# A change to a kernel

A Trainium2 kernel in raw Bass for eight cores. Each change is traced through the code before it is run; then its result is given, and at the end why.

## The inputs

The reference program's inputs, by name, type and shape, before any split over the cores:

~~~text
x: float32 [1, 96, 512, 512]
L0_conv_qkv_w: float32 [288, 96]
L0_conv_qkv_b: float32 [288]
L0_conv_dw_w: float32 [288, 1, 3, 3]
L0_conv_dw_b: float32 [288]
L0_conv_proj_w: float32 [96, 96]
L0_conv_proj_b: float32 [96]
L0_conv_temperature: float32 [6, 1, 1]
L0_conv_rel_bias_table: float32 [225, 6]
L0_ffn_W1: float32 [384, 96]
L0_ffn_b1: float32 [384]
L0_ffn_W2: float32 [96, 384]
L0_ffn_b2: float32 [96]
~~~

## The kernel

This version passes the check below. Parts that the changes do not touch are left out, as marked.

~~~python
import concourse.bass as bass
from concourse import mybir
from contextlib import ExitStack
FP32, FP16, FP8 = mybir.dt.float32, mybir.dt.float16, mybir.dt.float8e5
ALU, ACT, AX = mybir.AluOpType, mybir.ActivationFunctionType, mybir.AxisListType
CORES = 8
WS = 8
NP = WS * WS
NW = 8
PX = NW * NP
NQ = PX // 128
STEPS = (0, -1, 1)
XB = 4
CB = 2
OB = 2
def qkv_row_order(C, PC):
    rows = [range(0, C), range(2 * C, 2 * C + PC), range(C, 2 * C), range(2 * C + PC, 2 * C + 2 * PC),
            range(2 * C + 2 * PC, 3 * C)]
    return [i for r in rows for i in r]
def metaformer_block_kernel(nc, x_chan, x_pix, conv_rows, dw_taps, matrices, rel_table, out):
    N, C = x_chan.shape[0], x_chan.shape[1]
    HEADS = rel_table.shape[0]
    HD = C // HEADS
    PAIRS = HEADS // 2
    PC = 2 * HD
    KA = C + 1
    CONV = 3 * C
    WIDE = 2 * 128
    DY = 3 * CONV
    E = 128 - C
    KR = 3 * E + 6
    MT = (matrices.shape[1] - 128 - NW // 2 * PC - 7 - NP - C) // (1 + 128 + C)
    HID = MT * 128
    SIDE = 2 * WS - 1
    REL_RUN = (WS - 1) * SIDE + WS
    TILE_M = [C + PC, C + PC, PC]
    ctx = ExitStack()
    with ctx:
        ctx.enter_context(nc.allow_non_contiguous_dma(reason="small weights and the bias table"))
        def sb(name, shape, dt=FP32):
            return ctx.enter_context(nc.sbuf_tensor(name, shape, dt))
        def sem(name):
            return ctx.enter_context(nc.semaphore(name))
        mats = sb("mats", [128, matrices.shape[1]])
        at = 0
        def part(rows, cols):
            nonlocal at
            at += cols
            return mats[0:rows, at - cols:at]
        ident = part(128, 128)
        head_mask = part(C, NW // 2 * PC)
        row_parity, col_parity = part(C, 2), part(128, 2)
        edge_rows = part(128, NP)[3 * E:KR, :]
        proj_bias, temp_col, b2_col, b1_col = part(C, 1), part(C, 1), part(C, 1), part(128, MT)
        projT, w1_f = part(C, C), part(C, HID)
        w2_f = part(128, MT * C)
        eps = sb("eps", [128, 2, NQ])
        rows = sb("rows", [128, 3, C + 11])
        dw_all = sb("dw_all", [KA, 3, DY])
        row_max = sb("row_max", [128, 3, 3])
        row_scale = sb("row_scale", [128, 3])
        row_inv = sb("row_inv", [128, 3])
        unscale = sb("unscale", [128, 3])
        w_scaled = sb("w_scaled", [128, 3, KA])
        b_scaled = sb("b_scaled", [128, 3, KA])
        wT = sb("wT", [KA, CONV])
        folded = sb("folded", [KA, 3, DY])
        fold_hi = sb("fold_hi", [KA, 3, DY], FP16)
        fold_lo = sb("fold_lo", [KA, 3, DY], FP16)
        conv_a = sb("conv_a", [128, 3, DY], FP16)
        conv_b = sb("conv_b", [128, 3, DY], FP16)
        conv_r = sb("conv_r", [KR, DY], FP16)
        w1T = sb("w1T", [C, HID], FP8)
        w2T = sb("w2T", [128, MT * C], FP8)
        b1_q, b2_q = sb("b1_q", [128, MT], FP8), sb("b2_q", [C, 1], FP8)
        b1_f, b2_f = sb("b1_f", [128, MT]), sb("b2_f", [C, 1])
        rel_rows = sb("rel_rows", [128, HEADS, WS * SIDE])
        rel_max = sb("rel_max", [128, HEADS])
        rel_shift = sb("rel_shift", [128, HEADS, NP])
        rel_exp = sb("rel_exp", [128, HEADS, NP])
        rel_bias = rel_rows[:, :, :].rearrange("p r (a b) -> p r a b", b=SIDE)[:, :, ::-1, WS - 1::-1]
        xc = sb("xc", [C, CB, PX])
        xp = sb("xp", [128, XB, NQ, C])
        ln_st, ln_mv = sb("ln_st", [128, 2, NQ, 6]), sb("ln_mv", [128, 2, NQ, 2])
        ln_var, ln_log, ln_y, ln_ta, ln_tb, ln_r, ln_nb = (
            sb(f"ln_{n}", [128, 2, NQ]) for n in ("var", "log", "y", "ta", "tb", "r", "nb"))
        xn = [sb("xn1", [128, NQ, C]), sb("xn2", [128, NQ, C], FP8)]
        ident_q = sb("ident_q", [128, 128], FP8)
        x1_pix = sb("x1_pix", [128, NQ, C])
        xa = sb("xa", [128, 2, PX], FP16)
        xb = sb("xb", [128, 2, PX], FP16)
        xr = sb("xr", [KR, 2, PX], FP16)
        qv_sb = sb("qv_sb", [C + PC, 2, PX])
        kv_sb = sb("kv_sb", [C + PC, 2, PX])
        v2_sb = sb("v2_sb", [NW // 2 * PC, 2, 2 * NP])
        v_sb = sb("v_sb", [C, 2, PX])
        qk_sq = sb("qk_sq", [C, 2, PX])
        qk_ss = sb("qk_ss", [C, 2, NW])
        qk_cl = sb("qk_cl", [C, 2, NW])
        qk_ln = sb("qk_ln", [C, 2, NW])
        qk_y = sb("qk_y", [C, 2, NW])
        qk_ta = sb("qk_ta", [C, 2, NW])
        qk_tb = sb("qk_tb", [C, 2, NW])
        qk_r = sb("qk_r", [C, 2, NW])
        qn = sb("qn", [C, 2, PX])
        kn = sb("kn", [C, PX])
        kx = sb("kx", [C, 2, NW, 2, NP])
        qT = sb("qT", [128, NW // 2, C])
        kT = sb("kT", [128, NW // 2, C])
        p_sp = sb("p_sp", [128, 2, PAIRS, NW // 2, 2, NP])
        z_sp = sb("z_sp", [128, PAIRS, NW // 2, 2])
        rz_sp = sb("rz_sp", [128, NW // 2, PAIRS, 2])
        vn = sb("vn", [128, NW // 2, C])
        g_ch = sb("g_ch", [C, NW, PC])
        gm_ch = sb("gm_ch", [C, NW])
        gs_ch = sb("gs_ch", [C, NW, PC])
        e_ch = sb("e_ch", [C, NW, PC])
        z_ch = sb("z_ch", [C, NW])
        rz_ch = sb("rz_ch", [C, NW])
        a_ch = sb("a_ch", [C, NW, PC])
        aT_ch = sb("aT_ch", [C, 2, NW, PC])
        u_sb = sb("u_sb", [C, PX])
        att_sb = sb("att_sb", [C, PX])
        x1 = sb("x1", [C, 2, PX])
        x2q = sb("x2q", [C, PX], FP8)
        h16 = sb("h16", [128, MT, PX], FP16)
        hb16 = sb("hb16", [128, MT, PX], FP16)
        hq = sb("hq", [128, MT, PX], FP8)
        f16 = sb("f16", [C, PX], FP16)
        fb16 = sb("fb16", [C, PX], FP16)
        o_sb = sb("o_sb", [C, OB, PX])
        conv_ps = [ctx.enter_context(nc.psum_tensor(f"conv_ps{j}", [128, PX], FP32)) for j in range(3)]
        turn_ps = ctx.enter_context(nc.psum_tensor("turn_ps", [128, 2, 512], FP32))
        wide_ps = ctx.enter_context(nc.psum_tensor("wide_ps", [128, 3, 512], FP32))
# ... lines 135 to 146 left out
        names = ("cva cvb cvc qv kv v2 qsq ksq qss kss qkcl qkln qky qkta qktb qkr qn kn "
                 "tq tk qT kT sp p_sp z_sp rz_sp gps g_ch gm_ch gs_ch "
                 "pb e_ch z_ch rz_ch a_ch aT_ch vps vn ups u0 u1 attps att_sb yps x1 x2ps x2q hps h16 hb16 hq fps f16 "
                 "fb16 out xps1 xh_hi xh_lo xT2 xs2").split()
        names += "st1 st2 mv1 mv2 lnvar lnlog lny lnta lntb lnr lnnb xn1 xn2".split()
        done = {n: sem("s_" + n) for n in names}
        def after(eng, name, unit, per=1):
            if 0 <= unit < N:
                eng.wait_ge(done[name], (unit + 1) * per)
        def after_latest(eng, *steps):
            for step in steps:
                if 0 <= step[1] < N:
                    return after(eng, *step)
        def live(unit):
            return 0 <= unit < N
        LAG = 5
        def after_set(eng, name, u):
            eng.wait_ge(done[name], u + 1)
        def sides(u):
            return slice(0 if live(u) else 1, 2 if live(u - LAG) else 1)
        PARTS = [STEPS[i] + 1 for i in range(3)]
        UPPER_MOVES = 2
        MOVES = 8
        BIAS_MOVES = 3
        THIRDS = 5
        PARTED = HEADS
        def parted(eng, unit):
            if 0 <= unit < N:
                eng.wait_ge(s_kx[unit % 2], 16 * PARTED * (unit // 2 + 1))
        V_PARTS = 2 + NW // 2
        def gathered(eng, unit):
            if 0 <= unit < N:
                eng.wait_ge(s_v[unit % 2], 16 * V_PARTS * (unit // 2 + 1))
        ROW = WS * 2
        def by_pair(ap):
            return ap.rearrange("p (i r m) -> p i r m", r=WS, m=ROW)
        def unpaired(ap):
            return ap.rearrange("p (i n h) -> p i h n", n=NP, h=2)
        def both_heads():
            return wide_ps[0:C, 0:2, :].rearrange("p h (i a n) -> p (h i) a n", a=2, n=NP)
        def by_half(ap):
            return ap.rearrange("p (i h n) -> p i h n", n=NP, h=2)
        def per_window(ap):
            return ap.rearrange("p (w n) -> p w n", n=NP)
        SLOTS = range(-5, N - 3)
        LAST_SLOTS = range(N - 3, N + 2)
        def units(t):
            return t + 5, t + 4, t + 3, t + 2, t + 1, t, t - 1, t - 2
        def last_units(t):
            return units(t)[3:]
        FILLS = 5
        PREPS = 6
        TURNS = 6
        block = ctx.enter_context(nc.Block())
        @block.sync
        def _(sp):
            def load_pix(u):
                if live(u):
                    after(sp, "xn1", u - XB, NQ)
                    sp.dma_start(xp[:, u % XB, :, :], x_pix[u]).then_inc(s_xp[u % XB], 16)
            def load_chan(u):
                if live(u):
                    after(sp, "x1", u - CB)
                    sp.dma_start(xc[:, u % CB, :], x_chan[u]).then_inc(s_xc[u % CB], 16)
            def part_heads(n):
                after(sp, "kn", n)
                after(sp, "sp", n - 2, PAIRS)
                for h in range(HEADS):
                    rows_h = slice(h * HD, (h + 1) * HD)
                    sp.dma_start(kx[rows_h, n % 2, :, h % 2, :], per_window(kn[rows_h, :])).then_inc(s_kx[n % 2], 16)
            def gather_v(n):
                after(sp, "qv", n)
                after(sp, "v2", n)
                after(sp, "kv", n)
                after(sp, "vps", n - 2)
                side = n % 2
                sp.dma_start(v_sb[0:PC, side, :], qv_sb[C:C + PC, side, :]).then_inc(s_v[side], 16)
                for i in range(NW // 2):
                    sp.dma_start(v_sb[2 * PC:C, side, i * 2 * NP:(i + 1) * 2 * NP],
                                 v2_sb[i * PC:(i + 1) * PC, side, :]).then_inc(s_v[side], 16)
                sp.dma_start(v_sb[PC:2 * PC, side, :], kv_sb[C:C + PC, side, :]).then_inc(s_v[side], 16)
            def move_thirds(a):
                after(sp, "xh_hi", a)
                side = a % 2
                sp.dma_start(xa[C:128, side, :], xa[E:2 * E, side, :]).then_inc(s_thirds[side], 16)
                sp.dma_start(xb[C:128, side, :], xa[0:E, side, :]).then_inc(s_thirds[side], 16)
                for dy in STEPS:
                    r0, r1 = max(0, -dy), WS - max(0, dy)
                    sp.dma_start(by_pair(xr[(dy + 1) * E:(dy + 2) * E, side, :])[:, :, r0:r1, :],
                                 by_pair(xa[2 * E:C, side, :])[:, :, r0 + dy:r1 + dy, :]).then_inc(s_thirds[side], 16)
# ... lines 237 to 280 left out
        def _(act):
            act.dma_start(mats[:, :], matrices).then_inc(s_mats, 16)
            nc.scalar.preload_act_table_set("natural_log_exp_and_others")
            for half in range(2):
                for rn in range(WS):
                    p0 = half * NP + rn * WS
                    act.dma_start(
                        rel_rows[p0:p0 + WS, :, 0:REL_RUN],
                        bass.AP(rel_table.tensor, rn * SIDE,
                                [[1, WS], [SIDE * SIDE, HEADS], [1, REL_RUN]])).then_inc(s_rel, 16)
            def normalise(g):
                after_set(act, "lnnb", g + LAG)
                after(act, "x2ps", g - 1)
                for j in range(NQ):
                    nc.scalar.activation(xn[1][:, j, :], x1_pix[:, j, :], ACT.Identity, bias=ln_nb[:, 1, j:j + 1],
                                         scale=ln_r[:, 1, j:j + 1], saturate=False).then_inc(done["xn2"], 1)
            def guess(u):
                i = sides(u)
                after_set(act, "lnvar", u)
                nc.scalar.activation(ln_log[:, i, :], ln_var[:, i, :], ACT.Ln).then_inc(done["lnlog"], 1)
                after_set(act, "lnlog", u)
                nc.scalar.activation(ln_y[:, i, :], ln_log[:, i, :], ACT.Exp, scale=-0.5).then_inc(done["lny"], 1)
            act.wait_ge(s_turned, TURNS)
            nc.scalar.activation(wT[:, :], turn_ps[0:KA, 0, 0:CONV], ACT.Copy).then_inc(s_wT, 1)
            act.wait_ge(s_fill, FILLS)
            guess(0)
            for i, dy in enumerate(PARTS):
                act.wait_ge(s_fold, i + 1)
                nc.scalar.activation(fold_hi[:, dy, :], folded[:, dy, :], ACT.Copy).then_inc(s_hi, 1)
            def evacuate(u, j, dst, name):
                gathered(act, u - 2)
                nc.scalar.activation(by_half(dst[:, u % 2, :]), unpaired(conv_ps[j][:, :]), ACT.Copy,
                                     scale=unscale[:, j:j + 1]).then_inc(done[name], 1)
            def square(u, j, sq_name, sum_name):
                after(act, sum_name, u - 1)
                nc.scalar.activation(qk_sq[:, j, :], conv_ps[j][0:C, :], ACT.Square,
                                     scale=unscale[0:C, j:j + 1]).then_inc(done[sq_name], 1)
            def evacuate_v2(c):
                after(act, "cvc", c)
                gathered(act, c - 2)
                nc.scalar.activation(v2_sb[:, c % 2, :].rearrange("p (h n) -> p h n", h=2),
                                     conv_ps[2][:, 0:2 * NP].rearrange("p (n h) -> p h n", h=2), ACT.Copy,
                                     scale=unscale[:, 2:3]).then_inc(done["v2"], 1)
            def spatial_exp(s, r):
                act.wait_ge(done["sp"], s * PAIRS + r + 1)
                nc.scalar.activation(p_sp[:, s % 2, r, :, :, :].rearrange("p w a n -> p (w a n)"), wide_ps[:, r, :],
                                     ACT.Exp).then_inc(done["p_sp"], 1)
            def weighted_v(m):
                after(act, "ups", m)
                nc.scalar.activation(per_window(u_sb), both_heads()[:, :, 0, :], ACT.Copy, scale=row_parity[:, 0:1])\
                   .then_inc(done["u0"], 1)
            def guess_norms(n):
                after(act, "qkcl", n)
                nc.scalar.activation(qk_ln[:, :, :], qk_cl[:, :, :], ACT.Ln).then_inc(done["qkln"], 1)
                after(act, "qkln", n)
                nc.scalar.activation(qk_y[:, :, :], qk_ln[:, :, :], ACT.Exp, scale=-0.5)\
                  .then_inc(done["qky"], 1)
            def spatial_exps(s):
                after(act, "ups", s - 2)
                after(act, "z_sp", s - 2)
                for r in range(PAIRS):
                    spatial_exp(s, r)
            def channel_exp(s):
                after(act, "gs_ch", s)
                nc.scalar.activation(e_ch[:, :, :], gs_ch[:, :, :], ACT.Exp).then_inc(done["e_ch"], 1)
            def attended(m):
                after(act, "attps", m)
                nc.scalar.activation(att_sb[:, :], conv_ps[2][0:C, :], ACT.Copy).then_inc(done["att_sb"], 1)
            def eight_bits(g, bank):
                after(act, "x2ps", g)
                nc.scalar.activation(x2q[:, :], conv_ps[bank][0:C, :], ACT.Copy, saturate=False)\
                  .then_inc(done["x2q"], 1)
            def hidden_sums(g):
                after(act, "hps", g)
                nc.scalar.activation(h16[:, :, :], wide_ps[:, :, :], ACT.Copy).then_inc(done["h16"], 1)
            def turned_qk(n):
                after(act, "tq", n)
                nc.scalar.activation(qT[:, :, :].rearrange("p a c -> p (a c)"), turn_ps[:, 0, 0:NQ * C],
                                     ACT.Copy).then_inc(done["qT"], 1)
                after(act, "tk", n)
                nc.scalar.activation(kT[:, :, :].rearrange("p a c -> p (a c)"), turn_ps[:, 1, 0:NQ * C],
                                     ACT.Copy).then_inc(done["kT"], 1)
            def hidden_bits(g):
                after(act, "hb16", g, MT)
                nc.scalar.activation(hq[:, :, :], hb16[:, :, :], ACT.Copy, saturate=False)\
                  .then_inc(done["hq"], 1)
            def attended_pixels(m):
                after(act, "xT2", m)
                nc.scalar.activation(x1_pix[:, :, :].rearrange("p j c -> p (j c)"), conv_ps[2][:, 0:NQ * C],
                                     ACT.Copy).then_inc(done["xs2"], 1)
            def network_sums(g, bank):
                after(act, "fps", g)
                after(act, "fb16", g - 1)
                nc.scalar.activation(f16[:, :], bank[0:C, :], ACT.Copy).then_inc(done["f16"], 1)
            for t in SLOTS:
                b, a, c, n, s, m, g, f = units(t)
                if live(n):
                    after(act, "cvb", n)
                    evacuate(n, 1, kv_sb, "kv")
                    square(n, 1, "ksq", "kss")
                if live(c):
                    evacuate_v2(c)
                if live(g):
                    normalise(g)
                if live(n):
                    guess_norms(n)
                if live(f):
                    network_sums(f, wide_ps[:, 2, :])
                if live(m):
                    weighted_v(m)
                if live(g):
                    eight_bits(g, 2)
                if live(a):
                    after(act, "xps1", a)
                    nc.scalar.activation(xa[0:C, a % 2, :], conv_ps[1][0:C, :], ACT.Copy)\
                      .then_inc(done["xh_hi"], 1)
                if a == 0:
                    act.wait_ge(s_lo, 3)
                    for dy in range(3):
                        act.dma_start(conv_r[3 * E + 3 + dy:3 * E + 4 + dy, :], fold_lo[C:KA, dy, :])\
                           .then_inc(s_bias, 16)
                if live(c):
                    after(act, "cva", c)
                    evacuate(c, 0, qv_sb, "qv")
                    square(c, 0, "qsq", "qss")
                if live(m):
                    attended(m)
                if live(s):
                    spatial_exps(s)
                    channel_exp(s)
# ... lines 411 to 423 left out
            for t in LAST_SLOTS:
# ... lines 425 to 432 left out
                if live(f):
                    network_sums(f, conv_ps[0])
                if live(n):
                    guess_norms(n)
# ... lines 437 to 457 left out
        def _(dve):
            dve.wait_ge(s_rows, 16)
            for i, cols in enumerate((slice(0, KA), slice(C + 2, C + 11), slice(C + 1, C + 2))):
                last = nc.vector.tensor_reduce(row_max[:, :, i], rows[:, :, cols], AX.X, ALU.max,
                                               apply_absolute_value=True)
            last.then_inc(s_prep, 1)
            dve.wait_ge(s_prep, 1)
# ... lines 465 to 484 left out
            def statistics(i, u, src):
                for j in range(NQ):
                    nc.vector.bn_stats(ln_st[:, i - 1, j, :], src(j)).then_inc(done[f"st{i}"], 1)
                after(dve, f"st{i}", u, NQ)
                for j in range(NQ):
                    nc.vector.bn_aggr(ln_mv[:, i - 1, j, :], ln_st[:, i - 1, j, :]).then_inc(done[f"mv{i}"], 1)
            def variances(u):
                i = sides(u)
                after(dve, "mv1", u, NQ)
                after(dve, "mv2", u - LAG, NQ)
                nc.vector.tensor_tensor(ln_var[:, i, :], ln_mv[:, i, :, 1], eps[:, i, :], ALU.add)\
                  .then_inc(done["lnvar"], 1)
# ... lines 497 to 516 left out
            def lower_input(a):
                after(dve, "xh_hi", a)
                nc.vector.tensor_tensor(xb[0:C, a % 2, :], conv_ps[1][0:C, :], xa[0:C, a % 2, :],
                                        ALU.subtract).then_inc(done["xh_lo"], 1)
            def sum_squares(n, half, sq_name, name):
                after(dve, sq_name, n)
                nc.vector.tensor_reduce(qk_ss[:, half, :].rearrange("p (i h) -> p i h", h=2),
                                        unpaired(qk_sq[:, half, :]), AX.X, ALU.add).then_inc(done[name], 1)
            def refine_all(u):
                for step in range(4):
                    refine(u + LAG, step)
# ... lines 528 to 540 left out
            def unit_norm(n, j, dst, src, name):
                nc.vector.tensor_tensor(per_window(dst), per_window(src[0:C, n % 2, :]),
                                        qk_r[:, j, :].unsqueeze(2).to_broadcast([C, NW, NP]),
                                        ALU.mult).then_inc(done[name], 1)
            def fold(i, dy):
                def tiles(ap):
                    return ((ap[:, 0:3 * WIDE], 0, WIDE), (ap[:, 3 * WIDE:DY], WIDE, CONV))
# ... lines 548 to 552 left out
                if i == 0:
                    last.then_inc(s_middle, 1)
                    dve.wait_ge(s_middle, 1)
                    for dst, o0, o1 in tiles(folded[:, dy, :]):
                        centre = dst[:, o1 - o0:2 * (o1 - o0)]
                        last = nc.vector.tensor_tensor(centre, centre, turn_ps[0:KA, 1, o0:o1], ALU.add)
                last.then_inc(s_fold, 1)
            def lower_half(i, dy):
                dve.wait_ge(s_hi, i + 1)
                nc.vector.tensor_tensor(fold_lo[:, dy, :], folded[:, dy, :], fold_hi[:, dy, :], ALU.subtract)\
                  .then_inc(s_lo, 1)
            def setup_between(b, s):
                if b == 0:
# ... lines 566 to 568 left out
                    dve.wait_ge(s_taps, 16 * 2)
                    for i, dy in enumerate(PARTS):
                        fold(i, dy)
                        if i < 2:
                            refine(0, 2 * i)
                            refine(0, 2 * i + 1)
                    for i, dy in enumerate(PARTS):
                        lower_half(i, dy)
                    dve.wait_ge(s_mats, 16)
# ... lines 578 to 583 left out
                if b == 1:
# ... lines 585 to 594 left out
                    nc.vector.tensor_copy(b2_q[:, :], b2_col, saturate=False).then_inc(s_ffn, 1)
                    nc.vector.tensor_copy(w1T[:, :], w1_f, saturate=False)
                    nc.vector.tensor_copy(w2T[:, :], w2_f, saturate=False).then_inc(s_ffn, 1)
                    dve.wait_ge(s_ffn, 2)
# ... lines 599 to 603 left out
            def clamp_squares(n):
                after(dve, "kss", n)
                nc.vector.tensor_scalar(qk_cl[:, :, :], qk_ss[:, :, :], 1e-24, None, ALU.max)\
                  .then_inc(done["qkcl"], 1)
            def scale_scores(s):
                after(dve, "gps", s)
                nc.vector.scalar_tensor_tensor(
                    g_ch[:, :, :].rearrange("p (h w) c -> p h (w c)", h=2), turn_ps[0:C, :, 0:NW // 2 * PC],
                    temp_col, head_mask.unsqueeze(1).to_broadcast([C, 2, NW // 2 * PC]),
                    ALU.mult, ALU.add).then_inc(done["g_ch"], 1)
            def channel_max(s):
                after(dve, "g_ch", s)
                nc.vector.tensor_reduce(gm_ch[:, :], g_ch[:, :, :], AX.X, ALU.max).then_inc(done["gm_ch"], 1)
            def norm_q(n):
                after(dve, "sp", n - 2, PAIRS)
                after(dve, "tq", n - 2)
                after(dve, "qkr", n)
                unit_norm(n, 0, qn[:, n % 2, :], qv_sb, "qn")
            def norm_k(n):
                after(dve, "tk", n - 1)
                parted(dve, n - 1)
                unit_norm(n, 1, kn[:, :], kv_sb, "kn")
            def shift_scores(s):
                after(dve, "gm_ch", s)
                nc.vector.tensor_tensor(gs_ch[:, :, :], g_ch[:, :, :],
                                        gm_ch[:, :].unsqueeze(2).to_broadcast([C, NW, PC]),
                                        ALU.subtract).then_inc(done["gs_ch"], 1)
            def channel_sums(s):
                after(dve, "e_ch", s)
                nc.vector.tensor_reduce(z_ch[:, :], e_ch[:, :, :], AX.X, ALU.add).then_inc(done["z_ch"], 1)
            def channel_inverse(s):
                after(dve, "z_ch", s)
                nc.vector.reciprocal(rz_ch[:, :], z_ch[:, :]).then_inc(done["rz_ch"], 1)
            def channel_weights(s):
                after(dve, "rz_ch", s)
                nc.vector.tensor_tensor(a_ch[:, :, :], e_ch[:, :, :],
                                        rz_ch[:, :].unsqueeze(2).to_broadcast([C, NW, PC]),
                                        ALU.mult).then_inc(done["a_ch"], 1)
            def add_input(m):
                after(dve, "yps", m)
                dve.wait_ge(s_xc[m % CB], 16 * (m // CB + 1))
                after(dve, "out", m - 2)
                nc.vector.scalar_tensor_tensor(x1[:, m % 2, :], conv_ps[2][0:C, :], proj_bias,
                                               xc[:, m % CB, :], ALU.add, ALU.add).then_inc(done["x1"], 1)
            def hidden_bias(g):
                after(dve, "h16", g)
                for j in range(MT):
                    nc.vector.tensor_scalar(hb16[:, j, :], h16[:, j, :], b1_f[:, j:j + 1], 0.0,
                                            ALU.add, ALU.max).then_inc(done["hb16"], 1)
            def spatial_sums(s):
                after(dve, "pb", s, PAIRS)
                nc.vector.tensor_reduce(z_sp[:, :, :, :].rearrange("p r w a -> p (r w a)"),
                                        p_sp[:, s % 2, :, :, :, :].rearrange("p r w a n -> p (r w a) n"), AX.X, ALU.add)\
                  .then_inc(done["z_sp"], 1)
            def turn_weights(s):
                after(dve, "a_ch", s)
                nc.vector.transpose(aT_ch[:, s % 2, :, :].rearrange("p w c -> p (w c)"),
                                    a_ch[:, :, :].rearrange("p w d -> p (w d)")).then_inc(done["aT_ch"], 1)
            def spatial_inverse(s):
                after(dve, "z_sp", s)
                nc.vector.reciprocal(rz_sp[:, :, :, :], z_sp[:, :, :, :].rearrange("p r w a -> p w r a"))\
                  .then_inc(done["rz_sp"], 1)
            def statistics_2(m):
                after(dve, "xs2", m)
                statistics(2, m, lambda j: x1_pix[:, j, :])
            def divide_v(s):
                after(dve, "rz_sp", s)
                after(dve, "vps", s)
                nc.vector.tensor_tensor(
                    vn[:, :, :].rearrange("p w (h d) -> p (w h) d", d=HD),
                    turn_ps[:, 0, 0:NQ * C].rearrange("p (h d) -> p h d", d=HD),
                    rz_sp[:, :, :, :].rearrange("p w r a -> p (w r a)").unsqueeze(2)
                    .to_broadcast([128, NW // 2 * HEADS, HD]), ALU.mult).then_inc(done["vn"], 1)
            def second_heads(m):
                after(dve, "u0", m)
                nc.vector.scalar_tensor_tensor(per_window(u_sb), both_heads()[:, :, 1, :], row_parity[:, 1:2],
                                               per_window(u_sb), ALU.mult, ALU.add).then_inc(done["u1"], 1)
            def network_bias(g):
                after(dve, "f16", g)
                after(dve, "out", g - 1)
                nc.vector.tensor_scalar(fb16[:, :], f16[:, :], b2_f[:, 0:1], None, ALU.add)\
                  .then_inc(done["fb16"], 1)
# ... lines 686 to 781 left out
        def _(pool):
            fills = ((b_scaled[:, :, :], 0.0), (eps[:, 0, :], 1e-6), (eps[:, 1, :], 1e-5),
                     (xr[0:3 * E, :, :], 0.0), (kx[:, :, :, :, :], 0.0))
            for i, (dst, value) in enumerate(fills):
                nc.gpsimd.memset(dst, value).then_inc(s_fill, 1)
                pool.wait_ge(s_fill, i + 1)
            def normalise(u):
                after_set(pool, "lnnb", u)
                for j in range(NQ):
                    nc.gpsimd.tensor_scalar(xn[0][:, j, :], xp[:, u % XB, j, :], ln_r[:, 0, j:j + 1],
                                            ln_nb[:, 0, j:j + 1], ALU.mult, ALU.add).then_inc(done["xn1"], 1)
            def position_bias(s):
                if s == 0:
                    pool.wait_ge(s_rel16, 1)
                for r in range(PAIRS):
                    pool.wait_ge(done["p_sp"], s * PAIRS + r + 1)
                    weights = p_sp[:, s % 2, r, :, :, :].rearrange("p w a n -> p w (a n)")
                    table = rel_exp[:, 2 * r:2 * r + 2, :].rearrange("p a n -> p (a n)")
                    nc.gpsimd.tensor_tensor(weights, weights,
                                            table.unsqueeze(1).to_broadcast([128, NW // 2, 2 * NP]),
                                            ALU.mult).then_inc(done["pb"], 1)
            def add_residual(g):
                after(pool, "fb16", g)
                if g >= OB:
                    pool.wait_ge(s_o[g % OB], 16 * (g // OB))
                nc.gpsimd.tensor_tensor(o_sb[:, g % OB, :], x1[:, g % 2, :], fb16[:, :], ALU.add)\
                  .then_inc(done["out"], 1)
# ... lines 809 to 824 left out
        def _(pe):
            mm = nc.tensor.matmul
            pe.wait_ge(s_mats, 16)
            pe.wait_ge(s_prep, PREPS)
            for i, src in enumerate((w_scaled, b_scaled)):
                for j, rows_j in enumerate(TILE_M):
                    o0 = j * TILE_M[0]
                    nc.tensor.transpose(turn_ps[0:KA, i, o0:o0 + rows_j], src[0:rows_j, j, :],
                                        ident[0:rows_j, 0:rows_j]).then_inc(s_turned, 1)
            def conv(c, j, first, last):
                def cols(dx):
                    return slice((dx + 1) * WIDE + j * 128, (dx + 1) * WIDE + (j + 1) * 128)
                for k in range(first, last + 1):
                    dy, dx = (STEPS[k // 3], STEPS[k % 3]) if k < 9 else (0, STEPS[k - 9])
                    r0, r1, c0, c1 = max(0, -dy), WS - max(0, dy), max(0, -dx), WS - max(0, dx)
                    def grid(ap, dr, dc):
                        return by_pair(ap)[:, :, r0 + dr:r1 + dr, (c0 + dc) * 2:(c1 + dc) * 2]
                    dst = grid(conv_ps[j][:, :], 0, 0)
                    def shifted(x):
                        return grid(x[:, c % 2, :], dy, dx)
                    if k < 9:
                        mm(dst, conv_a[:, dy + 1, cols(dx)], shifted(xa), start=(k == 0), stop=False)
                        mm(dst, conv_b[:, dy + 1, cols(dx)], shifted(xb), start=False, stop=False)
                    else:
                        step = mm(dst, conv_r[:, cols(dx)], shifted(xr), start=False, stop=(k == 11))
                if last == 11:
                    step.then_inc(done[("cva", "cvb")[j]], 1)
            def conv2(c):
                for k in range(12):
                    dy, dx = (STEPS[k // 3], STEPS[k % 3]) if k < 9 else (0, STEPS[k - 9])
                    r0, r1, c0, c1 = max(0, -dy), WS - max(0, dy), max(0, -dx), WS - max(0, dx)
                    cols = slice(3 * WIDE + (dx + 1) * PC, 3 * WIDE + (dx + 2) * PC)
                    if k < 9:
                        both = ((conv_a[:, dy + 1, cols], xa), (conv_b[:, dy + 1, cols], xb))
                    else:
                        both = ((conv_r[:, cols], xr),)
                    for w, x in both:
                        for i in range(NW // 2):
                            def grid(ap, dr, dc):
                                rows = ap.rearrange("p (r m) -> p r m", m=ROW)
                                return rows[:, r0 + dr:r1 + dr, (c0 + dc) * 2:(c1 + dc) * 2]
                            last = mm(grid(conv_ps[2][i * PC:(i + 1) * PC, 0:2 * NP], 0, 0), w,
                                      grid(x[:, c % 2, i * 2 * NP:(i + 1) * 2 * NP], dy, dx),
                                      start=(k == 0 and x is xa), stop=(k == 11))
                last.then_inc(done["cvc"], 1)
            def to_pixels(dst, src):
                for j in range(NQ):
                    last = nc.tensor.transpose(dst[:, j * C:(j + 1) * C], src[:, j * 128:(j + 1) * 128],
                                               ident[0:C, 0:C])
                return last
            def to_channels(dst, src):
                for j in range(NQ):
                    last = nc.tensor.transpose(dst[:, j * 128:(j + 1) * 128], src[:, j, :], ident)
                return last
            def scores(s):
                for w in range(NW):
                    half, col = w % 2 * NP, w // 2 * 2 * NP
                    for r in range(PAIRS):
                        ch = slice(r * PC, (r + 1) * PC)
                        last = mm(wide_ps[half:half + NP, r, col:col + 2 * NP], qn[ch, s % 2, w * NP:(w + 1) * NP],
                                  kx[ch, s % 2, w, :, :].rearrange("p a n -> p (a n)"),
                                  start=True, stop=True)
                        if w == NW - 1:
                            last.then_inc(done["sp"], 1)
            def weigh_v(m):
                after(pe, "vn", m)
                after_latest(pe, ("h16", m - 2), ("p_sp", m, PAIRS))
                for w in range(NW // 2):
                    for r in range(PAIRS):
                        for h in range(2):
                            px = slice(h * NP, (h + 1) * NP)
                            last = mm(wide_ps[r * PC:(r + 1) * PC, h, w * 2 * NP:(w + 1) * 2 * NP],
                                      vn[px, w, r * PC:(r + 1) * PC],
                                      p_sp[px, m % 2, r, w, :, :].rearrange("p a n -> p (a n)"),
                                      start=True, stop=True)
                last.then_inc(done["ups"], 1)
            def channel_scores(s):
                after(pe, "kT", s)
                for i in range(NW // 2):
                    for h in range(2):
                        p = slice(h * NP, (h + 1) * NP)
                        for r in range(PAIRS):
                            ch = slice(r * PC, (r + 1) * PC)
                            last = mm(turn_ps[ch, h, i * PC:(i + 1) * PC], qT[p, i, ch], kT[p, i, ch],
                                      start=True, stop=True)
                last.then_inc(done["gps"], 1)
            def spatial_scores(s):
                after(pe, "u1", s - 1)
                parted(pe, s)
                after(pe, "qn", s)
                scores(s)
            def weigh_channels(m):
                after(pe, "u1", m)
                after(pe, "aT_ch", m)
                if live(m + 3):
                    after(pe, "v2", m + 3)
                    after(pe, "x2q", m - 1)
                else:
                    after(pe, "xs2", m - 1)
                for i in range(NW):
                    w = i % (NW // 2) * 2 + i // (NW // 2)
                    for r in range(PAIRS):
                        ch = slice(r * PC, (r + 1) * PC)
                        last = mm(conv_ps[2][ch, w * NP:(w + 1) * NP], aT_ch[ch, m % 2, i, :],
                                  u_sb[ch, i * NP:(i + 1) * NP], start=True, stop=True)
                last.then_inc(done["attps"], 1)
            def turn_normalised(g, bank):
                after(pe, "xn2", g, NQ)
                if bank == 2:
                    after(pe, "v2", g + 4)
                if bank == 1:
                    after(pe, "ksq", g + 3)
                if g == 0:
                    pe.wait_ge(s_ffn, 1)
                for j in range(NQ):
                    last = mm(conv_ps[bank][0:C, j * 128:(j + 1) * 128], xn[1][:, j, :], ident_q[:, :],
                              start=True, stop=True)
                last.then_inc(done["x2ps"], 1)
            def hidden_layer(g):
                after(pe, "x2q", g)
                after(pe, "p_sp", g + 2, PAIRS)
                if g == 0:
                    pe.wait_ge(s_ffn, 2)
                for j in range(MT):
                    last = mm(wide_ps[:, j, :], w1T[:, j * 128:(j + 1) * 128], x2q[:, :], start=True, stop=True)
                last.then_inc(done["hps"], 1)
            def project(m):
                after(pe, "att_sb", m)
                mm(conv_ps[2][0:C, :], projT, att_sb[:, :], start=True, stop=True).then_inc(done["yps"], 1)
            def turn_qk(n):
                after(pe, "kn", n)
                after(pe, "g_ch", n - 1)
                to_pixels(turn_ps[:, 0, :], qn[:, n % 2, :]).then_inc(done["tq"], 1)
                to_pixels(turn_ps[:, 1, :], kn).then_inc(done["tk"], 1)
            def turn_attended(m):
                after(pe, "x1", m)
                to_pixels(conv_ps[2], x1[:, m % 2, :]).then_inc(done["xT2"], 1)
            def output_layer(g, bank):
                after(pe, "hq", g)
                for j in range(MT):
                    last = mm(bank[0:C, :], w2T[:, j * C:(j + 1) * C], hq[:, j, :],
                              start=(j == 0), stop=(j == MT - 1))
                last.then_inc(done["fps"], 1)
            def turn_v(s):
                after(pe, "kT", s + 1)
                if not live(s + 1):
                    after(pe, "g_ch", s)
                gathered(pe, s)
                to_pixels(turn_ps[:, 0, :], v_sb[:, s % 2, :]).then_inc(done["vps"], 1)
            for t in SLOTS:
                b, a, c, n, s, m, g, f = units(t)
                if live(c):
                    if c == 0:
                        pe.wait_ge(s_edge, 1)
                        pe.wait_ge(s_upper, 16 * UPPER_MOVES)
                        pe.wait_ge(s_w, 16 * MOVES)
                        pe.wait_ge(s_bias, 16 * BIAS_MOVES)
                        after(pe, "xh_lo", c)
                    pe.wait_ge(s_thirds[c % 2], 16 * THIRDS * (c // 2 + 1))
                    after(pe, "xs2", g)
                    conv2(c)
                    after(pe, "qsq", n)
                    conv(c, 0, 0, 4)
                if live(f):
                    output_layer(f, wide_ps[:, 2, :])
                if live(m):
                    weigh_v(m)
                if live(s):
                    channel_scores(s)
                if live(g):
                    turn_normalised(g, 2)
                if live(c):
                    conv(c, 0, 5, 8)
                if live(a):
                    after(pe, "xn1", a, NQ)
                    after(pe, "ksq", n)
                    to_channels(conv_ps[1][0:C, :], xn[0]).then_inc(done["xps1"], 1)
                if live(c):
                    conv(c, 0, 9, 11)
                if live(m):
                    weigh_channels(m)
                if live(s):
                    after(pe, "f16", f)
                    spatial_scores(s)
                if live(n):
                    turn_qk(n)
                if live(m):
                    project(m)
                if live(a):
                    after(pe, "xh_lo", a)
                if live(g):
                    hidden_layer(g)
                if live(c):
                    conv(c, 1, 0, 2)
                if live(m):
                    turn_attended(m)
# ... lines 1021 to 1026 left out
            for t in LAST_SLOTS:
                n, s, m, g, f = last_units(t)
                if live(m):
                    weigh_v(m)
                if live(f):
                    output_layer(f, conv_ps[0])
                if live(s):
                    channel_scores(s)
                if live(m):
                    weigh_channels(m)
                if live(s):
                    spatial_scores(s)
                if live(g):
                    turn_normalised(g, 1)
                if live(n):
                    turn_qk(n)
                if live(s):
                    turn_v(s)
                if live(m):
                    project(m)
                if live(g):
                    hidden_layer(g)
                if live(m):
                    turn_attended(m)
def kernel(x, L0_conv_qkv_w, L0_conv_qkv_b, L0_conv_dw_w, L0_conv_dw_b, L0_conv_proj_w, L0_conv_proj_b,
           L0_conv_temperature, L0_conv_rel_bias_table, L0_ffn_W1, L0_ffn_b1, L0_ffn_W2, L0_ffn_b2):
    import numpy as np
    from concourse.bass_utils import run_bass_kernel_spmd
    x = np.asarray(x)
    _, C, H, Wd = x.shape
    heads = L0_conv_temperature.shape[0]
    hd = C // heads
    pc, hid = 2 * hd, L0_ffn_W1.shape[0]
    mt = hid // 128
    strips = x[0].reshape(C, CORES, H // CORES // WS, WS, Wd // WS // NW, NW, WS)
    strips = strips.transpose(1, 2, 4, 0, 5, 3, 6).reshape(CORES, -1, C, PX)
    by_pair = x[0].reshape(C, CORES, H // CORES // WS, WS, Wd // WS // NW, NW // 2, 2, WS)
    by_pair = by_pair.transpose(1, 2, 4, 0, 5, 3, 7, 6).reshape(CORES, -1, C, NQ, 128)
    by_pixel = by_pair.transpose(0, 1, 4, 3, 2)
    order = qkv_row_order(C, pc)
    by_row = np.concatenate([np.asarray(L0_conv_qkv_w), np.asarray(L0_conv_qkv_b)[:, None],
                             np.asarray(L0_conv_dw_b)[:, None], np.asarray(L0_conv_dw_w).reshape(3 * C, 9)], 1)[order]
    by_row = np.concatenate([by_row, np.zeros((3 * 128 - 3 * C, C + 11), np.float32)])
    conv_rows = np.ascontiguousarray(by_row.reshape(3, 128, C + 11).transpose(1, 0, 2))
    taps = np.asarray(L0_conv_dw_w).reshape(3 * C, 9)[order].T.reshape(3, 3, 3 * C)
    dw_taps = np.concatenate([taps[:, :, :256].reshape(3, -1), taps[:, :, 256:].reshape(3, -1)], 1)
    above = np.arange(NP) >= WS
    inside = np.stack([above, above | True, above[::-1]] * 2)
    edge_rows = np.zeros((128, NP), np.float32)
    edge_rows[C:C + 6] = inside
    row = np.arange(C)
    same_head = (row[:, None] % pc) // hd == np.arange(NW // 2 * pc)[None, :] % pc // hd
    parts = [np.eye(128, dtype=np.float32),
             np.where(same_head, 0.0, -1e30).astype(np.float32),
             np.stack([(row // hd) % 2 == 0, (row // hd) % 2 == 1], 1).astype(np.float32),
             np.stack([np.arange(128) < NP, np.arange(128) >= NP], 1).astype(np.float32),
             edge_rows,
             np.asarray(L0_conv_proj_b)[:, None],
             np.repeat(np.asarray(L0_conv_temperature).reshape(heads, 1), hd, 0),
             np.asarray(L0_ffn_b2)[:, None],
             np.asarray(L0_ffn_b1).reshape(mt, 128).T,
             np.asarray(L0_conv_proj_w).T,
             np.asarray(L0_ffn_W1).T,
             np.asarray(L0_ffn_W2).T.reshape(mt, 128, C).transpose(1, 0, 2).reshape(128, mt * C)]
    matrices = np.concatenate([np.concatenate([p, np.zeros((128 - p.shape[0], p.shape[1]), np.float32)])
                               for p in parts], 1)
    rel_table = np.ascontiguousarray(np.asarray(L0_conv_rel_bias_table).T)
    shared = {"conv_rows": conv_rows, "dw_taps": dw_taps, "matrices": matrices, "rel_table": rel_table}
    per_core = [dict(x_chan=np.ascontiguousarray(strips[i]), x_pix=np.ascontiguousarray(by_pixel[i]), **shared)
                for i in range(CORES)]
    nc = bass.Bass("TRN2", target_bir_lowering=False)
    args = [nc.dram_tensor(n, a.shape, mybir.dt.from_np(a.dtype), kind="ExternalInput").ap()
            for n, a in per_core[0].items()]
    args.append(nc.dram_tensor("out_0", per_core[0]["x_chan"].shape, FP32, kind="ExternalOutput").ap())
    metaformer_block_kernel(nc, *args)
    r = run_bass_kernel_spmd(nc, per_core, core_ids=list(range(CORES)))
    y = np.stack([r.results[i]["out_0"] for i in range(CORES)])
    y = y.reshape(CORES, H // CORES // WS, Wd // WS // NW, C, NW, WS, WS).transpose(3, 0, 1, 5, 2, 4, 6)
    return np.ascontiguousarray(y.reshape(1, C, H, Wd))
~~~

## The check

Each version is built for the chip and then run in the instruction-level simulator with its race detector on. The run must end, and the outputs must be finite and agree with the reference within bounds. A version can fail by a data race, a semaphore race, a deadlock, NaN or inf, wrong values, a read of memory that it has not written, or a refusal by the build. The simulator fills memory that was never written with NaN and refuses most reads of bytes that still belong to an earlier tile. The race detector takes semaphore waits and drains, with what follows from them, as order. Queue order serves between TensorE's matmuls and transposes, except in the row-tile case below; on another engine it does not order a compute instruction's write after an earlier compute instruction's read, whatever the distance. It also counts as data races, when nothing orders them, two engines on one PSUM bank and 32-partition quadrant, reads included; two matmuls from different row tiles of one tiling mode into one bank and quadrant; and two Pool instructions in which different Q7 cores both read or both write the same 16 partitions, the cores being counted from each operand's start partition. A wait on an engine's compute instruction covers its earlier compute instructions. Most reads of SBUF or PSUM bytes last written under another tensor's name are refused, padding included.

## Change 1, to the kernel above

~~~diff
--- before.py
+++ after.py
@@ -29,7 +29,7 @@
     DY = 3 * CONV
     E = 128 - C
     KR = 3 * E + 6
-    MT = (matrices.shape[1] - 128 - NW // 2 * PC - 7 - NP - C) // (1 + 128 + C)
+    MT = (matrices.shape[1] - 128 - NW // 2 * PC - 7 - NP - 2 * C) // (1 + 128 + C)
     HID = MT * 128
     SIDE = 2 * WS - 1
     REL_RUN = (WS - 1) * SIDE + WS
@@ -52,7 +52,7 @@
         row_parity, col_parity = part(C, 2), part(128, 2)
         edge_rows = part(128, NP)[3 * E:KR, :]
         proj_bias, temp_col, b2_col, b1_col = part(C, 1), part(C, 1), part(C, 1), part(128, MT)
-        projT, w1_f = part(C, C), part(C, HID)
+        projT, proj_nextT, w1_f = part(C, C), part(C, C), part(C, HID)
         w2_f = part(128, MT * C)
         eps = sb("eps", [128, 2, NQ])
         rows = sb("rows", [128, 3, C + 11])
@@ -345,7 +345,9 @@
                 nc.scalar.activation(e_ch[:, :, :], gs_ch[:, :, :], ACT.Exp).then_inc(done["e_ch"], 1)
             def attended(m):
                 after(act, "attps", m)
-                nc.scalar.activation(att_sb[:, :], conv_ps[2][0:C, :], ACT.Copy).then_inc(done["att_sb"], 1)
+                for half, bank in enumerate((conv_ps[2], turn_ps[:, 1, :])):
+                    nc.scalar.activation(att_sb[:, half * PX // 2:(half + 1) * PX // 2], bank[0:C, 0:PX // 2], ACT.Copy)\
+                      .then_inc(done["att_sb"], 1)
             def eight_bits(g, bank):
                 after(act, "x2ps", g)
                 nc.scalar.activation(x2q[:, :], conv_ps[bank][0:C, :], ACT.Copy, saturate=False)\
@@ -916,17 +918,20 @@
             def weigh_channels(m):
                 after(pe, "u1", m)
                 after(pe, "aT_ch", m)
+                after(pe, "g_ch", m + 1)
                 if live(m + 3):
                     after(pe, "v2", m + 3)
                     after(pe, "x2q", m - 1)
                 else:
                     after(pe, "xs2", m - 1)
-                for i in range(NW):
-                    w = i % (NW // 2) * 2 + i // (NW // 2)
+                for pair in range(NW // 2):
                     for r in range(PAIRS):
                         ch = slice(r * PC, (r + 1) * PC)
-                        last = mm(conv_ps[2][ch, w * NP:(w + 1) * NP], aT_ch[ch, m % 2, i, :],
-                                  u_sb[ch, i * NP:(i + 1) * NP], start=True, stop=True)
+                        for half in range(2):
+                            i, to = half * (NW // 2) + pair, (r + half) % PAIRS
+                            bank = turn_ps[:, 1, :] if half else conv_ps[2]
+                            last = mm(bank[to * PC:(to + 1) * PC, pair * NP:(pair + 1) * NP], aT_ch[ch, m % 2, i, :],
+                                      u_sb[ch, i * NP:(i + 1) * NP], start=True, stop=True)
                 last.then_inc(done["attps"], 1)
             def turn_normalised(g, bank):
                 after(pe, "xn2", g, NQ)
@@ -949,12 +954,17 @@
                     last = mm(wide_ps[:, j, :], w1T[:, j * 128:(j + 1) * 128], x2q[:, :], start=True, stop=True)
                 last.then_inc(done["hps"], 1)
             def project(m):
-                after(pe, "att_sb", m)
-                mm(conv_ps[2][0:C, :], projT, att_sb[:, :], start=True, stop=True).then_inc(done["yps"], 1)
+                after(pe, "att_sb", m, 2)
+                for half, rows_in in enumerate((projT, proj_nextT)):
+                    last = mm(by_half(conv_ps[2][0:C, :])[:, :, half, :], rows_in,
+                              att_sb[:, half * PX // 2:(half + 1) * PX // 2].rearrange("p (i n) -> p i n", n=NP),
+                              start=True, stop=True)
+                last.then_inc(done["yps"], 1)
             def turn_qk(n):
                 after(pe, "kn", n)
                 after(pe, "g_ch", n - 1)
                 to_pixels(turn_ps[:, 0, :], qn[:, n % 2, :]).then_inc(done["tq"], 1)
+                after(pe, "att_sb", n - 2, 2)
                 to_pixels(turn_ps[:, 1, :], kn).then_inc(done["tk"], 1)
             def turn_attended(m):
                 after(pe, "x1", m)
@@ -1086,6 +1096,7 @@
              np.asarray(L0_ffn_b2)[:, None],
              np.asarray(L0_ffn_b1).reshape(mt, 128).T,
              np.asarray(L0_conv_proj_w).T,
+             np.roll(np.asarray(L0_conv_proj_w).T, pc, axis=0),
              np.asarray(L0_ffn_W1).T,
              np.asarray(L0_ffn_W2).T.reshape(mt, 128, C).transpose(1, 0, 2).reshape(128, mt * C)]
     matrices = np.concatenate([np.concatenate([p, np.zeros((128 - p.shape[0], p.shape[1]), np.float32)])
~~~

### Trace

1. The hunks, in order.
 - `MT`: subtracts `2 * C` instead of `C`.
 - `mats`: adds `proj_nextT` (C by C) between `projT` and `w1_f`.
 - `attended`: two ACT copies, from `conv_ps[2]` and `turn_ps[:, 1, :]`, 256 columns each, into the two halves of `att_sb`; `att_sb` rises by 2 per unit.
 - `weigh_channels`: adds a wait on `g_ch` of m+1; half 0 goes to `conv_ps[2]`, half 1 to `turn_ps` bank 1, rotated by one 32-partition block.
 - `project`: waits with per=2 and issues two matmuls with interleaved output columns.
 - `turn_qk`: waits on `att_sb` of n-2, per=2, before the bank 1 transposes.
 - Host: `np.roll(proj.T, pc, axis=0)` in `parts`.

2. Sizes. `TILE_M` covers 2C+3PC = 3C rows, so C = 3·PC and PAIRS = 3. `p_sp` goes through one 512-column bank per pair, and `wide_ps` has three banks for MT = 3. The 32x32 `nc.vector.transpose` fits PC = 32, giving C = 96, HD = 16, E = 32, PX = 512, NQ = 4. Host columns: 128+128+2+2+64+3+3+96+96+384+288 = 1194. The formula gives 1194-128-128-7-64-192 = 675, and 675 // 225 = 3. The order of `part` calls (`projT`, `proj_nextT`, `w1_f`, `w2_f`) matches the order of `parts`. `mats` grows by 384 bytes per partition. `proj_nextT` is loaded by the existing whole-tensor DMA, and PE starts with `pe.wait_ge(s_mats, 16)`. It is written before its first read.

3. Is the index algebra right? Before, window slot i went to column block i%4·2 + i//4. Now i = half·4 + pair, so the target is 2·pair + half. Slot 0: half 0, pair 0, `conv_ps[2]` columns 0:64, `att_sb` columns 0:64, then `by_half(...)[:, 0, 0, :]`, columns 0:64. Slot 5: half 1, pair 1, `turn_ps` bank 1 columns 64:128, `att_sb` 320:384, then i=1, h=1, columns 192:256, block 3; the old value was 1·2+1 = 3. Slot 7 lands in block 7, as before. `half * PX // 2` parses as 0 and 256. Output and moving shapes are both [96, 4, 64].

4. Does the rotation match the weights? In half 1, pair r writes partitions of block (r+1)%3: r=0 to 32:64, r=1 to 64:96, r=2 to 0:32. Block b of `att_sb` in that half therefore holds channels of block b-1. `np.roll` by +32 along axis 0 puts row k-32 of `projT` at row k, so block b holds rows of block b-1, and block 0 holds block 2. The contraction over 96 rows gives the same sum.

5. Are the tile positions legal, and do row tiles collide? Stationary and moving operands both start at 32r with K = 32, and outputs start at 0, 32 or 64. In `conv_ps[2]`, quadrant r is written only by row tile r. In bank 1 of `turn_ps`, quadrant q is written only by row tile (q-1)%3: quadrant 0 by tile 64, quadrant 1 by tile 0, quadrant 2 by tile 32. The Trainium skill's PSUM page says that different row tiles of one tiling mode must not write one bank and quadrant at the same time; keeping the halves in separate banks satisfies this. No quadrant sees two row tiles.

6. Do the start flags harm anything? Every matmul in `weigh_channels` has start and stop set, so clearing bits in the bank loses no data. In `project` the second matmul clears bits that the first set, but the first's data remains and neither half accumulates. Per the same page only bits are cleared, so `add_input` reads all 512 columns as written.

7. Who else uses `turn_ps` bank 1 before `weigh_channels(m)`? In slot t, m = t, s = t+1, n = t+2. PE issues `channel_scores(s)`, writing both banks from two 64-row tiles; DVE reads both in `scale_scores(s)` and raises `g_ch` to s+1. `after(pe, "g_ch", m + 1)` waits for m+2 = s+1. For m=0 that is `g_ch` ≥ 2. This orders both the DVE read and the 64-row matmuls before it, since DVE waited on `gps`. ACT's `kT` read for s is older, because `channel_scores` waited on `kT`. The setup read in `fold` precedes too, because `g_ch` comes later from that same DVE and `s_fold` feeds the conv weights.

8. Who touches bank 1 afterwards? ACT's second copy waits on `attps`, incremented by the last matmul; the wait covers the earlier ones, both banks included. The next PE writer there is `turn_qk(n)`, which waits `att_sb` ≥ 2(n-1) = 2(m+1), covering both copies of unit m. Bank 0 transposes run ahead of this wait, but no copy reads bank 0 at that point. For n = 0 and 1 the unit is negative and no attention copy precedes.

9. The tail, where `turn_qk` stops. At t=N-3, n=N-1 waits for `att_sb` of N-3. At t=N-2, `channel_scores(N-1)` writes bank 1 after `kT` of N-1, which follows `tk` of N-1, which followed that wait. `weigh_channels(N-2)` waits for `g_ch` of N-1. At t=N-1 the `g_ch` wait is skipped as unit N is not live, yet PE already met `g_ch` = N the slot before. ACT's bank 1 read for N-2 is covered by `project(N-2)`, which waits 2(N-1). No access to bank 1 remains unordered.

10. Is `att_sb` itself safe? `attended(m)` overwrites what `project(m-1)` read; it waits on `attps` of m, an increment that PE issues after `project(m-1)`. The two copies write disjoint halves. With ACT the sole incrementer, values 2m+1 and 2m+2 come in order, and `project` waits for 2m+2. Printed waiters on this name both use per=2.

11. `conv_ps[2]`: `weigh_channels` keeps the waits on `v2`, `x2q` or `xs2`. ACT reads only columns 0:256, all written. `project` writes after both copies, and no PE writer of this bank sits between.

12. Can the new waits close a cycle in the main loop? `g_ch` of s needs `channel_scores(s)`, earlier on PE, and DVE reaching `scale_scores(s)`. `turn_qk` already needed that before `project(m)`, so `add_input(m)` is later on DVE. The new wait is stricter: it also precedes `spatial_scores(s)`. A DVE order with `spatial_sums(s)` ahead of `scale_scores(s)` would stop; that order is left out. On ACT, `attended(m)` stands before `spatial_exps(s)`, and its predecessors `xh_hi`, `qv` and `qsq` depend only on PE work before `weigh_channels(m)`. `turned_qk` is not among the printed calls before `attended`, so the `tk` wait on `att_sb` is fed.

13. Can they close one in the tail? `turn_v(N-1)` already waited on `g_ch` of N-1 before `project(N-2)`. At t=N-3, ACT must reach `attended(N-3)` before `turned_qk(N-1)`; those lines are left out. No printed line shows the reverse.

14. Is `norm_k` still covered? It waits on `tk` of n-1, which moved later but still marks the last read of `kn`; its new dependence is on `att_sb` of n-3, an earlier slot. No cycle follows.

15. Weighing. The riskiest new access is ACT reading `turn_ps` bank 1 between DVE's score read and PE's key transposes; `after(pe, "g_ch", m + 1)` and `after(pe, "att_sb", n - 2, 2)` close its two sides. Values, row tiles and counts agree. The remaining doubt is a deadlock through the unprinted DVE order or the ACT order of the last slots. The forecast is that the version passes.

Verdict before the run: it passes the check (chance of passing: 85 in 100).

### Result

The version passed the check. It also gave the right result on a Trainium2 chip.

## Why change 1 passed

A near version failed with a data race:

~~~text
PsumBankConflict: PSUM bank conflict (core 0): PE WRITE(conv_ps2) and the earlier PE WRITE(conv_ps2) both use PSUM bank 2, partitions 32-63, and nothing orders them: the earlier instruction is PE instruction #627 and engine PE is only synchronized with PE instructions through #586. PSUM collision: two Tensor Engine matmuls from different row tiles (stationary operands at SBUF partitions 0 and 32, tiling mode 32x32) write the same PSUM bank quadrant (partitions 32-63 and 32-63) without ordering. The PE array runs different row tiles of one tiling mode concurrently; on trn2 this is NRT error 1004 (PSUM_COLLISION) at 4 or more fp32 columns per matmul and silently wrong sums at 1-2 columns.
[cut]
~~~

From that version to this one (the hunks that bear on the fault; one other is left out):

~~~diff
--- before.py
+++ after.py
@@ -346,5 +346,7 @@
             def attended(m):
                 after(act, "attps", m)
-                nc.scalar.activation(att_sb[:, :], conv_ps[2][0:C, :], ACT.Copy).then_inc(done["att_sb"], 1)
+                for half, bank in enumerate((conv_ps[2], turn_ps[:, 1, :])):
+                    nc.scalar.activation(att_sb[:, half * PX // 2:(half + 1) * PX // 2], bank[0:C, 0:PX // 2], ACT.Copy)\
+                      .then_inc(done["att_sb"], 1)
             def eight_bits(g, bank):
                 after(act, "x2ps", g)
@@ -917,4 +919,5 @@
                 after(pe, "u1", m)
                 after(pe, "aT_ch", m)
+                after(pe, "g_ch", m + 1)
                 if live(m + 3):
                     after(pe, "v2", m + 3)
@@ -926,6 +929,7 @@
                         ch = slice(r * PC, (r + 1) * PC)
                         for half in range(2):
-                            i, w, to = half * (NW // 2) + pair, 2 * pair + half, (r + half) % PAIRS
-                            last = mm(conv_ps[2][to * PC:(to + 1) * PC, w * NP:(w + 1) * NP], aT_ch[ch, m % 2, i, :],
+                            i, to = half * (NW // 2) + pair, (r + half) % PAIRS
+                            bank = turn_ps[:, 1, :] if half else conv_ps[2]
+                            last = mm(bank[to * PC:(to + 1) * PC, pair * NP:(pair + 1) * NP], aT_ch[ch, m % 2, i, :],
                                       u_sb[ch, i * NP:(i + 1) * NP], start=True, stop=True)
                 last.then_inc(done["attps"], 1)
@@ -960,4 +965,5 @@
                 after(pe, "g_ch", n - 1)
                 to_pixels(turn_ps[:, 0, :], qn[:, n % 2, :]).then_inc(done["tq"], 1)
+                after(pe, "att_sb", n - 2, 2)
                 to_pixels(turn_ps[:, 1, :], kn).then_inc(done["tk"], 1)
             def turn_attended(m):
~~~

The easiest place to break is the rotation in `weigh_channels`. With PC = 32, the operands of pair `r` start at partition 32r, which is the row tile. Half 0 writes quadrant r and half 1 writes quadrant (r+1)%3.

The near version put both halves in `conv_ps[2]`. Quadrant 32-63 then got half 1 of r=0 (row tile 0) and half 0 of r=1 (row tile 32). The message names exactly those starts, that quadrant and "nothing orders them". The message does not name the window pair: it numbers the earlier write, PE instruction #627, and says that PE is synchronized with its own instructions only through #586.

Here `bank = turn_ps[:, 1, :] if half else conv_ps[2]` separates them. Quadrants 0, 1, 2 of `conv_ps[2]` come from tiles 0, 32, 64, and those of the turn bank from tiles 64, 0, 32. The deciding rule is in the message and in the Trainium skill's PSUM page: different row tiles of one tiling mode may not write one bank and quadrant unordered, and disjoint columns do not help.

The borrowed bank needs its own order. `after(pe, "g_ch", m + 1)` keeps the new writes behind DVE's score read and the score matmuls. `after(pe, "att_sb", n - 2, 2)` keeps the key transposes behind ACT's second copy. Removing either wait is not run.

The trace in hindsight. Step 5 decided it: it enumerated the row tiles per quadrant in both banks, and the near version's message confirms that rule. Steps 7 to 9 rightly close the order on the borrowed bank.

Two claims are false. The first is in step 12: `xh_hi`, `qv` and `qsq` "depend only on PE work before `weigh_channels(m)`". `evacuate` also waits for DMAs through `gathered(act, u - 2)`, `square` waits for DVE's `qss` of u-1, and for a = 0 ACT waits `s_lo` ≥ 3. The pass shows that these close no cycle. The second is in step 14: `tk` marks only PE's last read of `kn`. The DMAs of `part_heads` read `kn` too, and `norm_k` is held behind them by `parted(dve, n - 1)`, which the change leaves alone.

Steps 12 and 13 rested on left-out DVE and ACT order. The result settles their deadlock doubt for this version.

To carry over. When a rotation sends matmuls of several 32-row tiles to new output partitions, list the row tile against each bank and quadrant; if a half moves to a borrowed bank, check a wait before its first write and one before the next owner's write.
